# A change to a kernel

A Trainium2 kernel in raw Bass. Each change is traced through the code before it is run; then its result is given, and at the end why.

## The inputs

From the reference program:

~~~python
kernel_name = 'mk_macaron_d1_jaxref_r8_ea59f0'
~~~

The reference program's inputs, by name, type and shape:

~~~text
L0_attn_hidden_states: float32 [8, 256, 256]
L0_attn_in_proj_w: float32 [1408, 256]
L0_attn_conv_w: float32 [512, 1, 4]
L0_attn_conv_b: float32 [512]
L0_attn_dt_proj_w: float32 [512, 128]
L0_attn_dt_proj_b: float32 [512]
L0_attn_A_log: float32 [512, 16]
L0_attn_D_param: float32 [512]
L0_attn_out_proj_w: float32 [256, 512]
L0_attn_ln1_w: float32 [256]
L0_attn_ln2_w: float32 [256]
L0_attn_gate_w: float32 [1024, 256]
L0_attn_up_w: float32 [1024, 256]
L0_attn_down_w: float32 [256, 1024]
L0_ffn_gate_w: float32 [256, 32]
L0_ffn_wg: float32 [32, 256, 96]
L0_ffn_wu: float32 [32, 256, 96]
L0_ffn_wd: float32 [32, 96, 256]
L0_ffn_sg: float32 [256, 192]
L0_ffn_su: float32 [256, 192]
L0_ffn_sd: float32 [192, 256]
~~~

## The kernel

This version passes the check below. Parts that the changes do not touch are left out, as marked.

~~~python
import concourse.bass as bass
from concourse import mybir
from contextlib import ExitStack
P = 128
SEQ, BATCH, DM = 256, 8, 256
KC = DM // P
EXPERTS, FEXP, TOPK, FSH = 32, 96, 6, 192
DI, NST, DXB, RANK, TAPS = 512, 16, 128, 128, 4
JC = DI // P
INTER = 1024
EPS = 1e-5
ROUTED = EXPERTS * FEXP // P
FFN_CHUNKS = ROUTED + -(-FSH // P)
MLP_CHUNKS = INTER // P
PARTS = 3
TT = SEQ // P
# ... lines 17 to 24 stand in the diff
    **{f"mg{i}": {"load_paced": 1, f"mlp_gu{i}": 16} for i in range(MSLOTS)},
    **{f"md{i}": {"load_paced": 1, f"mlp_down{i}": 16} for i in range(MSLOTS)},
# ... lines 27 to 39 stand in the diff
    "r0": {"r_base": 1},
    "n1c": {"side_filled": 1, "centered": 1, "squared": 1},
    "n1r": {"squared": 1},
# ... lines 43 to 58 left out
    **{name: {"c_filled": 1, "scanned": 1, "read_out": 1, "y_sum": sums}
       for name, sums in (("unit_first", 0), ("unit", 1), ("unit_last", 3))},
# ... lines 61 to 63 left out
STARTS = {"x2_free": 16}
def kind_of(item):
    if item[0] == "n1":
# ... lines 67 to 72 stand in the diff
        return "x_first"
    if item[0] == "unit":
        return {0: "unit_first", PAIRS - 1: "unit_last"}.get(item[1] % PAIRS, "unit")
    return item[0]
def items_of(t):
    first, mamba, mlp, second = (0 <= t - lag < BATCH for lag in range(4))
# ... lines 79 to 81 left out
    hand = ([("hx", "f1")] if first else []) + ([("hx", "f2")] if second else [])
    hand += ([("rt2", "f1")] if first else []) + ([("rt2", "f2")] if second else [])
    keep = [("keep",)] if second else []
    keep += [("load",)] if following else []
    norms = [("n1", "lnA"), ("n2", "lnA"), ("n1", "rms1"), ("n2", "rms1")] if mamba else []
    project = ([("split", 0), ("x", 0), ("split", 1), ("x", 1), ("z", 0), ("split", 2), ("z", 1),
                ("dt", 0), ("dt", 1), ("sp",), ("sp_dt",), ("sp_x",), ("y0",)] if mamba else [])
    units = [(k, u) for u in range(UNITS) for k in ("ub", "unit")] if mamba else []
    last = [("yz",), ("outp",), ("n1", "rms2"), ("n2", "rms2")] if mamba else []
    r0 = ([("r0",)] if mamba else []) + ([("again",)] if first else [])
# ... lines 92 to 98 stand in the diff
    if not mlp:
# ... lines 100 to 107 stand in the diff
          "yz": 3.9, "outp": 3, "g": 1.3, "u": 1.3, "down": 1.7, "gum": 1.7, "cmb": 0.2}
SHORT = {"n1": 3, "n2": 8.0, "split": 2.25, "x": 5, "z": 3,
          "dt": 3, "sp": 3, "sp_dt": 3, "sp_x": 2, "y0": 2,
# ... lines 111 to 116 stand in the diff
        for it in items:
            out.append(at)
            at += length.get(it, length.get(it[0], 0.1))
        return [x / at for x in out]
    both = [(x, 0, i, it) for i, (x, it) in enumerate(zip(starts(heavy), heavy))]
    both += [(x, 1, i, it) for i, (x, it) in enumerate(zip(starts(light), light))]
    return [b[3] for b in sorted(both, key=lambda b: b[:3])]
def mlp_items():
    out = []
    for p in range(MLP_CHUNKS + 2):
        if p < MLP_CHUNKS:
            out.append(("gum", "mlp", p))
            if p + MSLOTS < MLP_CHUNKS:
                out.append(("mg", p + MSLOTS))
        if p >= 2:
            out.append(("down", "mlp", p - 2))
# ... lines 133 to 150 stand in the diff
       "r0": 0, "yz": 0}
LATE = {"centered", "normed", "gated", "hidden", "weighted", "residual", "x_hi", "x_split", "kept",
        "r_base", "routing", "comb_ready", "z_done", "padded", "conv", "x_done", "part_rest",
        "part_lo", "dt_fix", "dtx", "y_init", "decay_zero", "driven", "scanned", "read_out",
        "y_gated", "mixed", "y_sum", "w_split", "load_paced"} | {
            f"mlp_{w}{i}" for w in ("gu", "down") for i in range(MSLOTS)}
def late_order(items):
    out, held, left = [], None, 0
    for it in items:
# ... lines 160 to 168 left out
    return out + ([held] if held is not None else [])
USES = {
    "side": {"n1c": [("centered", 1)], "n2c": [("logged", 1)],
# ... lines 172 to 183 stand in the diff
        self.steps, self.loop_at = steps, loop_at
        self.before, self.base = [], []
        self.uses = {pool: [] for pool in USES}
        total = dict(STARTS)
        for n, items in enumerate(steps):
            self.base.append(dict(total))
            local, at, mine = {}, {it: {} for it in items}, {pool: [] for pool in USES}
# ... lines 191 to 210 left out
def macaron_kernel(nc, d):
# ... lines 212 to 216 left out
    TURNS = BATCH - 1 - 3
    spans = [(0 if t < BATCH else SEQ, 2 * SEQ if t >= 3 else SEQ) for t in times]
    led = Ledger(steps, TURNS, LOOP)
    ctx = ExitStack()
    with ctx:
        def sb(name, shape, dt=F32):
# ... lines 223 to 229 stand in the diff
        w_in = sb("w_in", [P, KC, PROJ])
        w_dt = sb("w_dt", [P, DI])
        w_out = sb("w_out", [P, JC, DM])
        vecs = sb("vecs", [P, JC, 3 + TAPS])
        lnw = sb("lnw", [P, 2, KC])
        a_neg = sb("a_neg", [P, JC, NST])
        mean_w = sb("mean_w", [P, P])
# ... lines 237 to 243 stand in the diff
        x1 = sb("x1", [P, KC, SEQ])
        hn = sb("hn", [P, KC, SEQ])
# ... lines 246 to 249 left out
              "f2": sb("xc_f2", [P, KC, SEQ])}
        x_hi = sb("x_hi", [P, KC, 2 * SEQ], F32R)
# ... lines 252 to 257 stand in the diff
        sq = sb("sq", [P, KC, SEQ])
        rstd = sb("rstd", [P, SEQ])
        hid = [sb(f"hid{i}", [P, 2 * SEQ]) for i in range(HSLOTS)]
# ... lines 261 to 263 left out
        dtx = sb("dtx", [P, JC, SEQ])
# ... lines 265 to 268 left out
        ring = sb("ring", [P, 4, 2, SEQ])
# ... lines 270 to 277 left out
        decay = [decays[:, i, :, :] for i in range(2)]
# ... lines 279 to 283 left out
        e_sc = sb("e_sc", [P, TT, EXPERTS])
        cm = sb("cm", [P, TT, EXPERTS])
        pace = sb("pace", [P, 1])
        pool_pace = sb("pool_pace", [P, 1])
# ... lines 288 to 294 stand in the diff
        sem = {s: ctx.enter_context(nc.semaphore(s)) for s in names}
        w_mean = ctx.enter_context(nc.semaphore("w_mean"))
# ... lines 297 to 299 left out
        w_ffn = [ctx.enter_context(nc.semaphore(f"w_ffn{i}")) for i in range(4)]
# ... lines 301 to 303 left out
        SLICES = [(0, 2), (2, 8), (8, 16), (16, FFN_CHUNKS)]
        block = ctx.enter_context(nc.Block())
        class Step:
# ... lines 307 to 316 left out
            def count(self, s, item, k, back=0):
                return self.value(s, led.base[self.n].get(s, 0) + self.at[item].get(s, 0) + k - back)
            def prior(self, s):
                v = led.base[self.n].get(s, 0)
                return self.value(s, v) if v else None
# ... lines 322 to 324 left out
            def side_of(self, item, w=0):
                return side[self.use("side", item, w) % SIDES]
            def gub_of(self, item):
                return gub[self.use("gub", item) % GUBS]
            def last_use(self, pool, item, w=0):
                mine, back = led.uses[pool][self.n], BANKS[pool]
                local = self.use(pool, item, w)
                if local >= back:
                    it, _, s, k = mine[local - back]
                    it = (ENDED_BY.get(it[0], it[0]),) + it[1:]
                    return [(s, self.count(s, it, k))]
                ends = {u[2] for u in mine[-back:]} if self.n == LOOP else set()
                n = self.n - 1
                while n > 0 and len(led.uses[pool][n]) < back:
                    n -= 1
                ends |= {u[2] for u in led.uses[pool][n][-back:]} if n >= 0 else set()
                return [(s, self.prior(s)) for s in sorted(ends)]
# ... lines 342 to 353 left out
        def pair(b):
            return b[:, :].rearrange("p (h s) -> p h s", h=2)
        def twice(ap):
            return ap.unsqueeze(1).broadcast_to([P, 2, SEQ])
        @block.sync
        def _(sp):
# ... lines 360 to 366 stand in the diff
                    if (least := s.prior("centered")) is not None:
                        sp.wait_ge(sem["centered"], least)
                    sp.dma_start(xin[:], d["x"][s.t() + 1]).then_inc(sem["x_loaded"], 16)
                    if s.n == 0:
# ... lines 371 to 386 stand in the diff
                            sp.wait_ge(sem["c_filled"], least)
                    sp.wait_ge(sem["part_lo"], s.count("part_lo", it, 1))
                    for q in range(4):
                        for a in range(PARTS):
# ... lines 391 to 397 left out
                            sp.dma_start(dst, src).then_inc(sem["stacked"], 16)
                if it[0] == "again":
                    if ("r0",) in s.at:
                        sp.wait_ge(sem["r_base"], s.count("r_base", ("r0",), 1))
                    sp.dma_start(x1[:], d["x"][s.t()]).then_inc(sem["x_again"], 16)
                if it[0] == "store":
                    sp.wait_ge(sem["residual"], s.count("residual", ("end", "f2"), KC))
                    sp.dma_start(d["out"][s.t() - 3], x2kept[:]).then_inc(sem["x2_free"], 16)
            walk(sp, do)
            sp.wait_ge(sem["x2_free"], STARTS["x2_free"] + 16 * BATCH)
        @block.tensor
        def _(pe):
            mm = nc.tensor.matmul
# ... lines 411 to 423 left out
            def do(s, it):
                kind = it[0]
                if kind == "g":
                    c = it[2]
                    if c == 0:
# ... lines 429 to 435 stand in the diff
                elif kind == "u":
                    for over, least in s.last_use("gub", it):
                        pe.wait_ge(sem[over], least)
                    glu_half(s, it, 1).then_inc(sem["u_filled"], 1)
                elif kind == "gum":
                    c = it[2]
                    if c == 0:
                        pe.wait_ge(sem["normed"], s.prior("normed"))
                    landed = f"mlp_gu{c % MSLOTS}"
                    if c < MSLOTS:
                        pe.wait_ge(sem[landed], s.prior(landed))
                    else:
                        pe.wait_ge(sem[landed], s.count(landed, ("mg", c), 16))
                    for over, least in s.last_use("gub", it):
                        pe.wait_ge(sem[over], least)
# ... lines 451 to 456 left out
                elif kind == "cmb":
                    c = it[2]
                    a, b = spans[s.n]
                    if c == 0:
# ... lines 461 to 469 stand in the diff
                    mlp = call == "mlp"
                    a, b = (0, SEQ) if mlp else spans[s.n]
                    if c == 0 and (least := s.count("residual", it, 0)) is not None:
                        pe.wait_ge(sem["residual"], least)
                    if not mlp and c < ROUTED:
                        pe.wait_ge(sem["weighted"], s.count("weighted", ("by_comb", call, c), 1))
# ... lines 476 to 481 stand in the diff
                            pe.wait_ge(sem[landed], s.prior(landed))
                        else:
                            pe.wait_ge(sem[landed], s.count(landed, ("md", c), 16))
                    h = hid[c % HSLOTS]
                    for k in range(KC):
                        w = wm_down[c % MSLOTS][:, k, :] if mlp else w_down[:, c, k * P:(k + 1) * P]
# ... lines 488 to 490 left out
                elif kind_of(it) == "n1c":
# ... lines 492 to 499 left out
                    for over, least in s.last_use("side", it):
                        pe.wait_ge(sem[over], least)
# ... lines 502 to 505 left out
                elif kind == "n2":
                    pe.wait_ge(sem["squared"], s.count("squared", ("n1", it[1]), 1))
                    for over, least in s.last_use("side", it):
                        pe.wait_ge(sem[over], least)
# ... lines 510 to 513 left out
                elif kind == "rt1":
# ... lines 515 to 518 left out
                    for over, least in s.last_use("side", it):
                        pe.wait_ge(sem[over], least)
# ... lines 521 to 527 left out
                elif kind == "rt2":
                    if s.n == 1:
                        pe.wait_ge(consts, 16 * 4)
                    pe.wait_ge(sem["routing"], s.prior("routing"))
                    for over, least in s.last_use("side", it):
                        pe.wait_ge(sem[over], least)
# ... lines 534 to 538 left out
                elif kind in ("z", "x", "split"):
# ... lines 540 to 547 left out
                    at = {"z": 2 * it[1] * P, "x": DI + 2 * it[1] * P,
# ... lines 549 to 555 left out
                elif kind == "dt":
                    pe.wait_ge(sem["part_hi"], s.count("part_hi", ("split", 0), 2))
                    for over, least in s.last_use("side", it):
                        pe.wait_ge(sem[over], least)
# ... lines 560 to 565 left out
                elif kind in ("ub", "unit"):
                    u = it[1]
                    j, p = u // PAIRS, u % PAIRS
                    if kind == "ub" and u == 0:
                        pe.wait_ge(sem["stacked"], s.count("stacked", ("split", 2), 16 * 4 * PARTS))
                    for over, least in s.last_use("side", it):
                        pe.wait_ge(sem[over], least)
# ... lines 573 to 581 left out
                    last.then_inc(sem["b_filled" if kind == "ub" else "c_filled"], 1)
                elif kind == "outp":
                    pe.wait_ge(sem["y_gated"], s.count("y_gated", ("yz",), 1))
                    for over, least in s.last_use("side", it):
                        pe.wait_ge(sem[over], least)
# ... lines 587 to 594 left out
        def _(act):
            A = nc.scalar.activation
            act.wait_ge(w_small, 16 * 4)
            A(a_neg[:], a_neg[:], ACT.Exp).then_inc(a_exp, 1)
            act.wait_ge(zeroed, 3)
            def do(s, it):
# ... lines 601 to 615 stand in the diff
                    filled = "m_filled" if kind == "gum" else "g_filled"
                    act.wait_ge(sem[filled], s.count(filled, it, 1))
                    if (least := s.count("down_done", ("down",) + it[1:], 1,
                                         back=HSLOTS if c >= 2 else 2)) is not None:
                        act.wait_ge(sem["down_done"], least)
                    A(hid[c % HSLOTS][:, a:b], s.gub_of(it)[:, a:b], ACT.Tanh,
                      scale=0.5).then_inc(sem["tanh_done"], 1)
                elif kind == "n1":
# ... lines 624 to 630 left out
                    A(sq[:], src[:], ACT.Square).then_inc(sem["squared"], 1)
                elif kind == "n2":
# ... lines 633 to 636 left out
                    A(rstd[:], rstd[:], ACT.Exp, scale=-0.5).then_inc(sem["rstd"], 1)
# ... lines 638 to 649 left out
                elif kind == "x":
                    act.wait_ge(sem["side_filled"], s.count("side_filled", it, 1))
                    if it[1] == 0 and (least := s.prior("y_sum")) is not None:
                        act.wait_ge(sem["y_sum"], least)
                    if (least := s.count("conv", it, 0)) is not None:
                        act.wait_ge(sem["conv"], least)
                    A(xpad[:, :, TAPS - 1:], pair(s.side_of(it)), ACT.Copy).then_inc(sem["x_padded"], 1)
                    act.wait_ge(sem["conv"], s.count("conv", it, 2 * TAPS))
                    act.wait_ge(sem["part_lo"], s.count("part_lo", ("split", it[1]), 1))
                    if (least := s.count("x_done", it, 0)) is not None:
                        act.wait_ge(sem["x_done"], least)
                    A(tmp[:], xs[:, 2 * it[1]:2 * it[1] + 2, :], ACT.Tanh).then_inc(sem["x_tanh"], 1)
                elif kind == "split":
                    act.wait_ge(sem["side_filled"], s.count("side_filled", it, 1))
                    if it[1] == 0 and (least := s.prior("scanned")) is not None:
                        act.wait_ge(sem["scanned"], least)
                    if it[1] == 0 and (least := s.prior("y_sum")) is not None:
                        act.wait_ge(sem["y_sum"], least)
# ... lines 668 to 670 left out
                    if it[1] == 0:
                        A(dtr, b[:, 1, :], ACT.Copy).then_inc(sem["part_hi"], 1)
                        A(parts[:, 0, 0, :], b[:, 0, :], ACT.Copy).then_inc(sem["part_hi"], 1)
                        act.wait_ge(sem["part_rest"], s.count("part_rest", it, 1))
                        A(parts[:, 1, 0, :], tmp[:, 0, :], ACT.Copy).then_inc(sem["part_mid"], 1)
                    else:
                        for h in range(2):
                            A(parts[:, 0, h, :], b[:, h, :], ACT.Copy).then_inc(sem["part_hi"], 1)
                        act.wait_ge(sem["part_rest"], s.count("part_rest", it, 1))
                        A(parts[:, 1, :, :], tmp[:], ACT.Copy).then_inc(sem["part_mid"], 1)
                elif kind == "dt":
                    act.wait_ge(sem["side_filled"], s.count("side_filled", it, 1))
                    if it[1] == 0:
                        act.wait_ge(sem["conv"], s.count("conv", ("x", 1), 2 * TAPS))
                        if (least := s.prior("y_sum")) is not None:
                            act.wait_ge(sem["y_sum"], least)
                        if (least := s.prior("decay")) is not None:
                            act.wait_ge(sem["decay"], least)
                    b = pair(s.side_of(it))
                    for h in range(2):
                        j = 2 * it[1] + h
                        A(ubuf[:, j, :], b[:, h, :], ACT.Abs, bias=vecs[:, j, 1:2]).then_inc(sem["dt_pre"], 1)
                        A(dts[:, j, :], b[:, h, :], ACT.Relu, bias=vecs[:, j, 1:2]).then_inc(sem["dt_pre"], 1)
                    act.wait_ge(sem["dt_pre"], s.count("dt_pre", it, 4))
                    u = ubuf[:, 2 * it[1]:2 * it[1] + 2, :]
                    A(u, u, ACT.Exp, scale=-1.0).then_inc(sem["dt_exp"], 1)
                elif kind == "sp":
                    act.wait_ge(sem["dt_exp"], s.count("dt_exp", ("dt", 1), 1))
                    act.wait_ge(sem["x_done"], s.count("x_done", ("x", 1), 1))
                    A(lbuf, ubuf, ACT.Ln, bias=1.0).then_inc(sem["dt_ln"], 1)
                elif kind == "ub":
                    u = it[1]
                    j, p = u // PAIRS, u % PAIRS
                    if u == 0:
                        act.wait_ge(sem["dt_fix"], s.count("dt_fix", ("sp_dt",), 2))
                        if s.n == 2:
                            act.wait_ge(a_ready, 1)
                    if u < 2:
                        act.wait_ge(sem["stacked"], s.count("stacked", ("split", 2), 16 * 4 * PARTS))
                        act.wait_ge(sem["decay_zero"], s.count("decay_zero", ("sp",), 2))
                    if (least := s.count("scanned", it, 1, back=2)) is not None:
                        act.wait_ge(sem["scanned"], least)
                    for h in range(2):
                        n = 2 * p + h
                        A(decay[u % 2][:, h, 1:SEQ], dts[:, j, 1:SEQ], ACT.Exp,
                          scale=a_neg[:, j, n:n + 1]).then_inc(sem["decay"], 1)
            walk(act, do)
        @block.vector
        def _(dve):
# ... lines 720 to 726 left out
            v.tensor_scalar(a_neg[:], a_neg[:], -1.0, None, ALU.mult).then_inc(a_ready, 1)
            v.tensor_copy(sc[:, :, EXPERTS:SCW], marks[:]).then_inc(a_ready, 1)
            v.tensor_scalar(vecs[:, :, 2:], vecs[:, :, 2:], 0.5, None, ALU.mult).then_inc(a_ready, 1)
            dve.wait_ge(a_ready, 3)
            def do(s, it):
                kind = it[0]
                if kind == "gum":
                    h, b = hid[it[2] % HSLOTS][:, 0:SEQ], s.gub_of(it)
                    dve.wait_ge(sem["tanh_done"], s.count("tanh_done", it, 1))
# ... lines 736 to 742 stand in the diff
                    if kind == "by_g":
                        of = ("g", "ff", c)
# ... lines 745 to 759 stand in the diff
                    dve.wait_ge(sem["down_done"], s.count("down_done", last, 1))
                    a = SEQ if call == "f2" else 0
                    src, dst, scale = {"f1": (x1, x1, 0.25), "mlp": (res, x2, 0.5),
                                       "f2": (x2kept, x2kept, 0.25)}[call]
                    if call == "mlp" and ("keep",) in s.at:
                        dve.wait_ge(sem["kept"], s.count("kept", ("keep",), 1))
                    if call == "f1":
                        dve.wait_ge(sem["x_again"], s.count("x_again", ("again",), 16))
                    for k in range(KC):
                        v.scalar_tensor_tensor(dst[:, k, :], acc[k][:, a:a + SEQ], scale, src[:, k, :],
                                               ALU.mult, ALU.add).then_inc(sem["residual"], 1)
# ... lines 771 to 776 left out
                elif kind == "keep":
                    dve.wait_ge(sem["x2_free"], s.prior("x2_free"))
                    v.tensor_copy(x2kept[:], x2[:]).then_inc(sem["kept"], 1)
# ... lines 780 to 790 left out
                elif kind == "n2":
                    dve.wait_ge(sem["rstd"], s.count("rstd", it, 1))
                    if it[1] in ("rms1", "rms2"):
                        dst = rn if it[1] == "rms1" else xn_mlp
                        i = 0 if it[1] == "rms1" else 1
                        if it[1] == "rms1" and (least := s.prior("decay")) is not None:
                            dve.wait_ge(sem["decay"], least)
                        for k in range(KC):
                            v.scalar_tensor_tensor(dst[:, k, :], hn[:, k, :], lnw[:, i, k:k + 1], rstd[:],
                                                   ALU.mult, ALU.mult).then_inc(sem["normed"], 1)
                    else:
                        dst = {"ln1": xc["f1"], "ln2": xc["f2"], "lnA": hn}[it[1]]
                        v.tensor_tensor(dst[:], dst[:], twice(rstd[:, :]), ALU.mult).then_inc(sem["normed"], 1)
                elif kind == "rt1":
                    route(s, it)
# ... lines 806 to 811 stand in the diff
                    j = 2 * it[1]
                    dve.wait_ge(sem["z_tanh"], s.count("z_tanh", it, 1))
                    v.scalar_tensor_tensor(z2[:, j:j + 2, :], z2[:, j:j + 2, :], 1.0, pair(s.side_of(it)),
                                           ALU.add, ALU.mult).then_inc(sem["z_done"], 1)
                elif kind == "x":
                    if it[1] == 0:
                        if (least := s.prior("y_sum")) is not None:
                            dve.wait_ge(sem["y_sum"], least)
# ... lines 820 to 839 left out
                    v.scalar_tensor_tensor(o, tmp[:], 1.0, o, ALU.add, ALU.mult).then_inc(sem["x_done"], 1)
                elif kind == "split":
                    if it[1] == 0 and (least := s.prior("y_sum")) is not None:
                        dve.wait_ge(sem["y_sum"], least)
# ... lines 844 to 851 left out
                    v.tensor_tensor(parts[:, 2, 0:n, :], tmp[:, 0:n, :], parts[:, 1, 0:n, :],
                                    ALU.subtract).then_inc(sem["part_lo"], 1)
                elif kind == "sp":
                    dve.wait_ge(sem["stacked"], s.count("stacked", ("split", 2), 16 * 4 * PARTS))
                    for i in range(2):
                        v.memset(decay[i][:, :, 0:1], 0.0).then_inc(sem["decay_zero"], 1)
                    dve.wait_ge(sem["dt_exp"], s.count("dt_exp", ("dt", 1), 1))
                    if (least := s.prior("driven")) is not None:
                        dve.wait_ge(sem["driven"], least)
                    v.tensor_scalar(dtx[:], ubuf, 1.0, -1.0, ALU.add, ALU.add).then_inc(sem["dt_fix"], 1)
                    dve.wait_ge(sem["dt_fix"], s.count("dt_fix", it, 1))
                    v.tensor_tensor(dtx[:], ubuf, dtx[:], ALU.subtract).then_inc(sem["dt_fix"], 1)
                elif kind == "sp_dt":
                    dve.wait_ge(sem["dt_fix"], s.count("dt_fix", ("sp",), 2))
                    dve.wait_ge(sem["dt_ln"], s.count("dt_ln", ("sp",), 1))
                    v.tensor_tensor(dtx[:], dtx[:], lbuf, ALU.add).then_inc(sem["dt_fix"], 1)
                    dve.wait_ge(sem["dt_fix"], s.count("dt_fix", it, 1))
                    v.tensor_tensor(dts[:], dtx[:], dts[:], ALU.add).then_inc(sem["dt_fix"], 1)
                elif kind == "sp_x":
                    dve.wait_ge(sem["dt_fix"], s.count("dt_fix", ("sp_dt",), 2))
                    dve.wait_ge(sem["x_done"], s.count("x_done", ("x", 1), 1))
                    v.tensor_tensor(dtx[:], dts[:], xs[:], ALU.mult).then_inc(sem["dtx"], 1)
                elif kind == "y0":
                    dve.wait_ge(sem["dtx"], s.count("dtx", ("sp_x",), 1))
                    for j in range(JC):
                        v.tensor_scalar(y[:, j, :], xs[:, j, :], vecs[:, j, 0:1], None,
                                        ALU.mult).then_inc(sem["y_init"], 1)
# ... lines 879 to 900 stand in the diff
                    v.tensor_tensor(w, w, pair(s.side_of(it)), ALU.mult).then_inc(sem["read_out"], 1)
                elif kind == "yz":
                    dve.wait_ge(sem["y_sum"], s.count("y_sum", ("unit", UNITS - 1), 3))
                    dve.wait_ge(sem["z_done"], s.count("z_done", ("z", 1), 1))
                    v.tensor_tensor(y[:], y[:], z2[:], ALU.mult).then_inc(sem["y_gated"], 1)
                elif kind == "outp":
# ... lines 907 to 909 left out
                    v.scalar_tensor_tensor(hn[:], b, 0.5, hn[:], ALU.mult, ALU.add).then_inc(sem["mixed"], 1)
                    v.scalar_tensor_tensor(res[:], b, 0.5, res[:], ALU.mult, ALU.add).then_inc(sem["mixed"], 1)
# ... lines 912 to 956 left out
        def _(pool):
            def do(s, it):
                if it[0] in ("mg", "md", "mgn", "mdn"):
                    c, gu = it[1], it[0][1] == "g"
                    signal, user = ("m_filled", "gum") if gu else ("down_done", "down")
                    if it[0][-1] != "n":
                        pool.wait_ge(sem[signal], s.count(signal, (user, "mlp", c - MSLOTS), 1))
# ... lines 964 to 969 left out
                    if gu:
                        pool.dma_start(wm_gu[c % MSLOTS][:], d["w_mlp"][c, :, 0:2 * KC]).then_inc(
                            sem[f"mlp_gu{c % MSLOTS}"], 16)
                    else:
                        pool.dma_start(wm_down[c % MSLOTS][:], d["w_mlp"][c, :, 2 * KC:3 * KC]).then_inc(
                            sem[f"mlp_down{c % MSLOTS}"], 16)
# ... lines 976 to 983 stand in the diff
                    add = nc.gpsimd.tensor_tensor
                    pool.wait_ge(sem["read_out"], s.count("read_out", it, 1))
                    if p == 1:
                        if j:
                            pool.wait_ge(sem["y_sum"], s.count("y_sum", it, 0))
                        add(ysum, ring[:, (u - 1) % 3], ring[:, u % 3], ALU.add).then_inc(sem["y_sum"], 1)
                    else:
                        pool.wait_ge(sem["y_sum"], s.count("y_sum", it, 0))
                        add(ysum, ysum, ring[:, u % 3], ALU.add).then_inc(sem["y_sum"], 1)
                    if p == PAIRS - 1:
                        pool.wait_ge(sem["y_sum"], s.count("y_sum", it, 1))
                        add(ysum[:, 0], ysum[:, 0], ysum[:, 1], ALU.add).then_inc(sem["y_sum"], 1)
                        if j == 0:
                            pool.wait_ge(sem["y_init"], s.count("y_init", ("y0",), JC))
                        pool.wait_ge(sem["y_sum"], s.count("y_sum", it, 2))
                        add(y[:, j], y[:, j], ysum[:, 0], ALU.add).then_inc(sem["y_sum"], 1)
            walk(pool, do, late=True)
def kernel(**inputs):
# ... lines 1002 to 1006 left out
    g = {k.removeprefix("L0_"): np.asarray(v) for k, v in inputs.items()}
    c = np.ascontiguousarray
    def feat(a):
        return c(a.reshape(a.shape[0] // P, P, a.shape[1]).transpose(1, 0, 2))
# ... lines 1011 to 1022 stand in the diff
    w_mlp = np.concatenate([hidden_chunks(g["attn_gate_w"]), hidden_chunks(g["attn_up_w"]),
                            g["attn_down_w"].T.reshape(MLP_CHUNKS, P, KC, P)], axis=2)
    win = g["attn_in_proj_w"]
    zr = np.arange(DI)
# ... lines 1027 to 1033 left out
    cr = np.concatenate([(DI + 2 * DXB + (8 * j + hd) * NST + 4 * q + n4).ravel() for j in range(JC)])
    order = np.concatenate([zr, xr, br, dr, cr])
    w_in = feat(c(win[order].T))
    vecs = np.concatenate([g["attn_D_param"][:, None], g["attn_dt_proj_b"][:, None],
                           g["attn_conv_b"][:, None], g["attn_conv_w"][:, 0, :]], axis=1)
    lnw = np.stack([g["attn_ln1_w"], g["attn_ln2_w"]])
# ... lines 1040 to 1047 stand in the diff
        "x": xt, "w_gu": w_gu, "w_down": down, "w_mlp": w_mlp,
        "w_router": feat(g["ffn_gate_w"]), "w_in": w_in, "w_dt": c(g["attn_dt_proj_w"].T),
        "w_out": feat(c(g["attn_out_proj_w"].T)),
        "vecs": feat(vecs), "lnw": c(lnw.reshape(2, KC, P).transpose(2, 0, 1)),
        "a_log": feat(g["attn_A_log"]),
        "mean_w": np.full((P, P), 1.0 / DM, np.float32), "ident": np.eye(P).astype(bf),
# ... lines 1054 to 1064 left out
~~~

## The check

Each version is built for the chip and then run in the instruction-level simulator with its race detector on. The run must end, and the outputs must be finite and agree with the reference within bounds. A version can fail by a data race, a semaphore race, a deadlock, NaN or inf, wrong values, a read of memory that it has not written, or a refusal by the build. The simulator fills memory that was never written with NaN and refuses most reads of bytes that still belong to an earlier tile.

## Change 1, to the kernel above

~~~diff
--- before.py
+++ after.py
@@ -17,8 +17,10 @@
 PAIRS = NST // 2
 UNITS = JC * PAIRS
 SCW = EXPERTS + 2
-WSLOTS, MSLOTS, HSLOTS = 3, 3, 3
-SIDES, GUBS = 2, 3
+WSLOTS, MSLOTS, HSLOTS = 8, 3, 4
+SIDES, GUBS = 3, 3
+TRIPLES, CSLOTS = ROUTED // 3, 3
+RAWS, WAHEAD = 3, 3
 GROWS = {
     "load": {"x_loaded": 16},
     "store": {"x2_free": 16},
@@ -27,13 +29,16 @@
     "again": {"x_again": 16},
     "hx": {"x_hi": 1, "x_split": 1},
     "keep": {"kept": 1},
+    **{f"raw{i}": {f"w_raw{i}": 16} for i in range(RAWS)},
     "ws": {"w_hi": 1, "w_split": 1},
+    **{f"keep_w{i}": {f"w_kept{i}": 16} for i in range(WSLOTS)},
+    **{f"wl{i}": {f"w_back{i}": 16} for i in range(WSLOTS)},
     "g": {"g_filled": 1, "tanh_done": 1},
     "by_g": {"gated": 1},
     "u": {"u_filled": 1},
     "by_u": {"hidden": 1},
     "gum": {"m_filled": 1, "tanh_done": 1, "gated": 1, "hidden": 1},
-    "cmb": {"comb_filled": 1},
+    "cmb": {"comb_filled": 1, "comb_copied": 1},
     "by_comb": {"weighted": 1},
     "down": {"down_done": 1},
     "end": {"residual": KC},
@@ -67,6 +72,12 @@
         return "n1r" if item[1] in ("rms1", "rms2") else "n1c"
     if item[0] == "n2":
         return "n2r" if item[1] in ("rms1", "rms2") else "n2c"
+    if item[0] in ("wl", "wln"):
+        return f"wl{item[1] % WSLOTS}"
+    if item[0] == "raw":
+        return f"raw{item[1] % RAWS}"
+    if item[0] == "keep_w":
+        return f"keep_w{item[1] % WSLOTS}"
     if item[0] in ("mg", "md", "mgn", "mdn"):
         return f"{item[0][:2]}{item[1] % MSLOTS}"
     if item == ("x", 0):
@@ -92,7 +103,7 @@
     ln2 = [("n1", "ln2"), ("n2", "ln2"), ("rt1", "f2")] if mlp else []
     ln1 = [("n1", "ln1"), ("n2", "ln1"), ("rt1", "f1")] if following else []
     ahead = [(k, c) for c in range(MSLOTS) for k in ("mgn", "mdn")] if 0 <= t + 1 - 2 < BATCH else []
-    ff = ffn_items(first, second)
+    ff = ffn_items(t, first, second)
     along = norms + project
     length = LENGTH if first and second else SHORT
     scan = r0 + (merge(units, ln2 + ln1, length) if units else ln2 + ln1) + last
@@ -100,8 +111,8 @@
         return hand + keep + merge(ff[:-TAIL], along + scan, length) + ahead + ff[-TAIL:]
     if not mamba:
         return hand + keep + mlp_items() + ahead + merge(ff[:-TAIL], scan, length) + ff[-TAIL:]
-    heavy = mlp_items() + ahead + ff[WSLOTS:]
-    return hand + ff[:WSLOTS] + heavy[:6] + keep + merge(heavy[6:-TAIL], along + scan, length) + heavy[-TAIL:]
+    heavy = mlp_items() + ahead + ff
+    return hand + heavy[:6] + keep + merge(heavy[6:-TAIL], along + scan, length) + heavy[-TAIL:]
 LENGTH = {"n1": 3, "n2": 5, "split": 2.25, "x": 10.0, "z": 3,
           "dt": 3, "sp": 3, "sp_dt": 3, "sp_x": 2, "y0": 2,
           "ub": 2, "unit": 2, ("unit", UNITS - 1): 8, "rt1": 8,
@@ -111,6 +122,7 @@
           "ub": 2, "unit": 2, ("unit", UNITS - 1): 8, "rt1": 8,
           "yz": 3.9, "outp": 3, "g": 1.3, "u": 1.3, "down": 1.7, "gum": 1.7, "cmb": 0.2}
 TAIL = 6
+DLAG = 3
 def merge(heavy, light, length):
     def starts(items):
         at, out = 0.0, []
@@ -133,18 +145,31 @@
             if p - 2 + MSLOTS < MLP_CHUNKS:
                 out.append(("md", p - 2 + MSLOTS))
     return out + [("end", "mlp")]
-def ffn_items(first, second):
+def last_in(slot):
+    return slot + (FFN_CHUNKS - 1 - slot) // WSLOTS * WSLOTS
+def ffn_items(t, first, second):
     if not (first or second):
         return []
-    out = [("ws", c) for c in range(WSLOTS)]
-    for p in range(FFN_CHUNKS + 2):
+    splits, more = t == 0, t + 1 < BATCH + 3
+    out = []
+    if splits:
+        out += [("raw", c) for c in range(RAWS)] + [("ws", c) for c in range(WAHEAD)]
+    for p in range(FFN_CHUNKS + DLAG):
         now, before = p < FFN_CHUNKS, 1 <= p <= FFN_CHUNKS
+        out += [("cmb", "ff", p // 3)] if p < ROUTED and p % 3 == 0 else []
         out += [("g", "ff", p)] if now else []
         out += [("by_u", "ff", p - 1)] if before else []
-        out += [("down", "ff", p - 2)] if p >= 2 else []
-        out += [("cmb", "ff", p - 1), ("by_comb", "ff", p - 1)] if 1 <= p <= ROUTED else []
+        out += [("by_comb", "ff", p - 1)] if 1 <= p <= ROUTED else []
+        out += [("down", "ff", p - DLAG)] if p >= DLAG else []
         out += [("by_g", "ff", p), ("u", "ff", p)] if now else []
-        out += [("ws", p + WSLOTS)] if p + WSLOTS < FFN_CHUNKS else []
+        if splits:
+            out += [("keep_w", p)] if now else []
+            out += [("raw", p + RAWS)] if p + RAWS < FFN_CHUNKS else []
+            out += [("ws", p + WAHEAD)] if p + WAHEAD < FFN_CHUNKS else []
+        elif p + WSLOTS < FFN_CHUNKS:
+            out += [("wl", p + WSLOTS)]
+        if now and more and p == last_in(p % WSLOTS):
+            out += [("wln", p % WSLOTS)]
     return out + ([("end", "f1")] if first else []) + ([("end", "f2"), ("store",)] if second else [])
 LAG = {"n1": 0, "n2": 3, "split": 0, "x": 0, "z": 1, "dt": 0, "sp": 1, "sp_dt": 0,
        "sp_x": 0, "y0": 0, "ub": 0, "unit": 1, "rt1": 3, "outp": 4,
@@ -172,12 +197,13 @@
              "n2r": [("logged", 1)], "rt1": [("rt_exp", 1)], "rt2": [("comb_ready", 1)],
              "z": [("z_done", 1)], "x": [("x_padded", 1)],
              "x_first": [("x_padded", 1)], "split": [("part_rest", 1)],
-             "dt": [("dt_pre", 4)], "ub": [("driven", 1)],
+             "dt": [("dt_pre", 4)], "ub": [("scanned", 1)],
              **{name: [("read_out", 1)] for name in ("unit_first", "unit", "unit_last")},
+             "cmb": [("comb_copied", 1)],
              "outp": [("mixed", 2)]},
     "gub": {"g": [("gated", 1)], "u": [("hidden", 1)], "gum": [("hidden", 1)]},
 }
-ENDED_BY = {"g": "by_g", "u": "by_u"}
+ENDED_BY = {"g": "by_g", "u": "by_u", "ub": "unit"}
 BANKS = {"side": SIDES, "gub": GUBS}
 class Ledger:
     def __init__(self, steps, turns, loop_at):
@@ -223,7 +249,8 @@
             return ctx.enter_context(nc.sbuf_tensor(name, shape, dt))
         def bank(name):
             return ctx.enter_context(nc.psum_tensor(name, [P, 512], F32))
-        w_gu = sb("w_gu", [P, FFN_CHUNKS, 2, KC, P])
+        w_halves = nc.dram_tensor("w_halves", [FFN_CHUNKS, P, 2, 2, KC, P], F32R, kind="Internal").ap()
+        w_raw = [sb(f"w_raw{i}", [P, 2, KC, P]) for i in range(RAWS)]
         w_down = sb("w_down", [P, FFN_CHUNKS, DM])
         w_router = sb("w_router", [P, KC, EXPERTS])
         PROJ = 2 * DI + DI + DXB + RANK
@@ -237,7 +264,7 @@
         eps_col = sb("eps_col", [P, 1])
         marks = sb("marks", [P, TT, 2])
         ident = sb("ident", [P, P], BF16)
-        sel_e = sb("sel_e", [PARTS * EXPERTS, ROUTED * P], BF16)
+        sel_e = sb("sel_e", [PARTS * EXPERTS, TRIPLES * P], BF16)
         sel_b = sb("sel_b", [PARTS * 32, NST * P], BF16)
         sel_c = sb("sel_c", [PARTS * 32, 4 * P], BF16)
         xin = sb("xin", [P, KC, SEQ])
@@ -252,6 +279,7 @@
         x_lo = sb("x_lo", [P, KC, 2 * SEQ], F32R)
         xn_mlp = sb("xn_mlp", [P, KC, SEQ])
         comb = sb("comb", [PARTS * EXPERTS, 2 * SEQ], BF16)
+        weight = [sb(f"weight{i}", [P, 2 * SEQ]) for i in range(CSLOTS)]
         wr = [sb(f"wr{i}", [P, 2, 2, KC, P], F32R) for i in range(WSLOTS)]
         wm_gu = [sb(f"wm_gu{i}", [P, 2 * KC, P]) for i in range(MSLOTS)]
         wm_down = [sb(f"wm_down{i}", [P, KC, P]) for i in range(MSLOTS)]
@@ -288,7 +316,6 @@
         csum = sb("csum", [P, TT])
         c3 = {call: sb(f"c3_{call}", [P, TT, PARTS * EXPERTS], BF16) for call in ("f1", "f2")}
         gub = [bank(f"gub{i}") for i in range(GUBS)]
-        cmb = bank("cmb")
         acc = [bank(f"acc{i}") for i in range(KC)]
         side = [bank(f"side{i}") for i in range(SIDES)]
         names = sorted({s for g in GROWS.values() for s in g})
@@ -360,7 +387,6 @@
             sp.dma_start(mean_w[:], d["mean_w"]).then_inc(w_mean, 16)
             def ffn_slice(i):
                 lo, hi = SLICES[i]
-                sp.dma_start(w_gu[:, lo:hi], d["w_gu"][:, lo:hi]).then_inc(w_ffn[i], 16)
                 sp.dma_start(w_down[:, lo:hi, :], d["w_down"][:, lo:hi, :]).then_inc(w_ffn[i], 16)
             def do(s, it):
                 if it[0] == "load":
@@ -371,16 +397,32 @@
                         for name, t in (("w_router", w_router), ("vecs", vecs), ("lnw", lnw),
                                         ("a_log", a_neg)):
                             sp.dma_start(t[:], d[name]).then_inc(w_small, 16)
-                        ffn_slice(0)
                         for name, t in (("ident", ident), ("sel_e", sel_e), ("sel_b", sel_b),
                                         ("sel_c", sel_c)):
                             sp.dma_start(t[:], d[name]).then_inc(consts, 16)
-                        ffn_slice(1)
-                    if s.n == 1:
-                        ffn_slice(2)
-                        ffn_slice(3)
+                if it[0] == "raw":
+                    c = it[1]
+                    if c >= RAWS:
+                        sp.wait_ge(sem["w_split"], s.count("w_split", ("ws", c - RAWS), 1))
+                    sp.dma_start(w_raw[c % RAWS][:], d["w_gu"][c]).then_inc(sem[f"w_raw{c % RAWS}"], 16)
+                    for i, (lo, hi) in enumerate(SLICES):
+                        if c == max(lo, RAWS - 1):
+                            ffn_slice(i)
+                    if c == FFN_CHUNKS - 4:
                         for name, t in (("w_in", w_in), ("w_dt", w_dt), ("w_out", w_out)):
                             sp.dma_start(t[:], d[name]).then_inc(w_mamba, 16)
+                if it[0] == "keep_w":
+                    c = it[1]
+                    sp.wait_ge(sem["w_split"], s.count("w_split", ("ws", c), 1))
+                    sp.dma_start(w_halves[c], wr[c % WSLOTS][:]).then_inc(sem[f"w_kept{c % WSLOTS}"], 16)
+                if it[0] in ("wl", "wln"):
+                    c = it[1]
+                    i = c % WSLOTS
+                    before = c - WSLOTS if it[0] == "wl" else last_in(i)
+                    sp.wait_ge(sem["u_filled"], s.count("u_filled", ("u", "ff", before), 1))
+                    if s.n <= 2:
+                        sp.wait_ge(sem[f"w_kept{i}"], 16 * (last_in(i) // WSLOTS + 1))
+                    sp.dma_start(wr[i][:], w_halves[c]).then_inc(sem[f"w_back{i}"], 16)
                 if it[0] == "split":
                     if it[1] == 0:
                         if (least := s.prior("c_filled")) is not None:
@@ -429,7 +471,13 @@
                         for call in ("f1", "f2"):
                             if ("hx", call) in s.at:
                                 pe.wait_ge(sem["x_split"], s.count("x_split", ("hx", call), 1))
-                    pe.wait_ge(sem["w_split"], s.count("w_split", ("ws", c), 1))
+                    back = f"w_back{c % WSLOTS}"
+                    if ("ws", c) in s.at:
+                        pe.wait_ge(sem["w_split"], s.count("w_split", ("ws", c), 1))
+                    elif c < WSLOTS:
+                        pe.wait_ge(sem[back], s.prior(back))
+                    else:
+                        pe.wait_ge(sem[back], s.count(back, ("wl", c), 16))
                     for over, least in s.last_use("gub", it):
                         pe.wait_ge(sem[over], least)
                     glu_half(s, it, 0).then_inc(sem["g_filled"], 1)
@@ -461,9 +509,9 @@
                         for call in ("f1", "f2"):
                             if ("rt2", call) in s.at:
                                 pe.wait_ge(sem["comb_ready"], s.count("comb_ready", ("rt2", call), 1))
-                    if (least := s.count("weighted", ("by_comb",) + it[1:], 1, back=1)) is not None:
-                        pe.wait_ge(sem["weighted"], least)
-                    mm(cmb[:, a:b], sel_e[:, c * P:(c + 1) * P], comb[:, a:b],
+                    for over, least in s.last_use("side", it):
+                        pe.wait_ge(sem[over], least)
+                    mm(s.side_of(it)[:, a:b], sel_e[:, c * P:(c + 1) * P], comb[:, a:b],
                        start=True, stop=True).then_inc(sem["comb_filled"], 1)
                 elif kind == "down":
                     _, call, c = it
@@ -476,6 +524,10 @@
                     else:
                         of = ("gum" if mlp else "by_u", call, c)
                         pe.wait_ge(sem["hidden"], s.count("hidden", of, 1))
+                    if s.n == 1:
+                        for i, (lo, hi) in enumerate(SLICES):
+                            if c == lo:
+                                pe.wait_ge(w_ffn[i], 16)
                     if mlp:
                         landed = f"mlp_down{c % MSLOTS}"
                         if c < MSLOTS:
@@ -601,15 +653,23 @@
                 kind = it[0]
                 if kind == "ws":
                     c = it[1]
-                    if s.n == 1:
-                        for i, (lo, hi) in enumerate(SLICES):
-                            if c == lo:
-                                act.wait_ge(w_ffn[i], 32)
+                    raw, kept = f"w_raw{c % RAWS}", f"w_kept{c % WSLOTS}"
+                    act.wait_ge(sem[raw], s.count(raw, ("raw", c), 16))
                     if c >= WSLOTS:
                         act.wait_ge(sem["u_filled"], s.count("u_filled", ("u", "ff", c - WSLOTS), 1))
-                    elif (least := s.prior("u_filled")) is not None:
-                        act.wait_ge(sem["u_filled"], least)
-                    A(wr[c % WSLOTS][:, 0], w_gu[:, c], ACT.Copy).then_inc(sem["w_hi"], 1)
+                        act.wait_ge(sem[kept], s.count(kept, ("keep_w", c - WSLOTS), 16))
+                    A(wr[c % WSLOTS][:, 0], w_raw[c % RAWS][:], ACT.Copy).then_inc(sem["w_hi"], 1)
+                elif kind == "cmb":
+                    c = it[2]
+                    a, b = spans[s.n]
+                    act.wait_ge(sem["comb_filled"], s.count("comb_filled", it, 1))
+                    if c >= CSLOTS:
+                        of = ("by_comb", "ff", 3 * (c - CSLOTS) + 2)
+                        act.wait_ge(sem["weighted"], s.count("weighted", of, 1))
+                    elif (least := s.prior("weighted")) is not None:
+                        act.wait_ge(sem["weighted"], least)
+                    A(weight[c % CSLOTS][:, a:b], s.side_of(it)[:, a:b], ACT.Copy).then_inc(
+                        sem["comb_copied"], 1)
                 elif kind in ("g", "gum"):
                     c = it[2]
                     a, b = (0, SEQ) if kind == "gum" else spans[s.n]
@@ -736,7 +796,7 @@
                     v.scalar_tensor_tensor(h, h, 1.0, b[:, 0:SEQ], ALU.add, ALU.mult).then_inc(sem["gated"], 1)
                     dve.wait_ge(sem["gated"], s.count("gated", it, 1))
                     v.tensor_tensor(h, h, b[:, SEQ:2 * SEQ], ALU.mult).then_inc(sem["hidden"], 1)
-                elif kind in ("by_g", "by_u", "by_comb"):
+                elif kind in ("by_g", "by_u"):
                     c = it[2]
                     a, b = spans[s.n]
                     h = hid[c % HSLOTS][:, a:b]
@@ -745,15 +805,11 @@
                         dve.wait_ge(sem["tanh_done"], s.count("tanh_done", of, 1))
                         v.scalar_tensor_tensor(h, h, 1.0, s.gub_of(of)[:, a:b], ALU.add,
                                                ALU.mult).then_inc(sem["gated"], 1)
-                    elif kind == "by_u":
+                    else:
                         of = ("u", "ff", c)
                         dve.wait_ge(sem["gated"], s.count("gated", ("by_g", "ff", c), 1))
                         dve.wait_ge(sem["u_filled"], s.count("u_filled", of, 1))
                         v.tensor_tensor(h, h, s.gub_of(of)[:, a:b], ALU.mult).then_inc(sem["hidden"], 1)
-                    else:
-                        dve.wait_ge(sem["hidden"], s.count("hidden", ("by_u", "ff", c), 1))
-                        dve.wait_ge(sem["comb_filled"], s.count("comb_filled", ("cmb", "ff", c), 1))
-                        v.tensor_tensor(h, h, cmb[:, a:b], ALU.mult).then_inc(sem["weighted"], 1)
                 elif kind == "end":
                     call = it[1]
                     last = ("down", "mlp", MLP_CHUNKS - 1) if call == "mlp" else ("down", "ff", FFN_CHUNKS - 1)
@@ -806,6 +862,8 @@
                 elif kind == "rt2":
                     dve.wait_ge(sem["side_filled"], s.count("side_filled", it, 1))
                     a = 0 if it[1] == "f1" else SEQ
+                    if (least := s.prior("comb_filled")) is not None:
+                        dve.wait_ge(sem["comb_filled"], least)
                     v.tensor_copy(comb[:, a:a + SEQ], s.side_of(it)[:, :].bitcast(BF16)[0:PARTS * EXPERTS, 0:SEQ]
                                   ).then_inc(sem["comb_ready"], 1)
                 elif kind == "z":
@@ -879,22 +937,22 @@
                 elif kind == "ub":
                     u = it[1]
                     j = u // PAIRS
-                    w = ring[:, u % 3, :, :]
                     if u == 0:
                         dve.wait_ge(sem["dtx"], s.count("dtx", ("sp_x",), 1))
-                    if u >= 3:
-                        by = u - 3 if (u - 3) % PAIRS else u - 2
-                        dve.wait_ge(sem["y_sum"], s.count("y_sum", ("unit", by), 1))
                     dve.wait_ge(sem["b_filled"], s.count("b_filled", it, 1))
-                    v.tensor_tensor(w, twice(dtx[:, j, :]), pair(s.side_of(it)),
-                                    ALU.mult).then_inc(sem["driven"], 1)
+                    b = pair(s.side_of(it))
+                    v.tensor_tensor(b, twice(dtx[:, j, :]), b, ALU.mult).then_inc(sem["driven"], 1)
                 elif kind == "unit":
                     u = it[1]
                     w = ring[:, u % 3, :, :]
                     dve.wait_ge(sem["decay"], s.count("decay", ("ub", u), 2))
                     dve.wait_ge(sem["driven"], s.count("driven", ("ub", u), 1))
-                    wf = w.rearrange("p h s -> p (h s)")
-                    v.tensor_tensor_scan(wf, decay[u % 2][:, :, :].rearrange("p h s -> p (h s)"), wf,
+                    if u >= 3:
+                        by = u - 3 if (u - 3) % PAIRS else u - 2
+                        dve.wait_ge(sem["y_sum"], s.count("y_sum", ("unit", by), 1))
+                    v.tensor_tensor_scan(w.rearrange("p h s -> p (h s)"),
+                                         decay[u % 2][:, :, :].rearrange("p h s -> p (h s)"),
+                                         s.side_of(("ub", u))[:, :],
                                          0.0, ALU.mult, ALU.add).then_inc(sem["scanned"], 1)
                     dve.wait_ge(sem["c_filled"], s.count("c_filled", it, 1))
                     dve.wait_ge(sem["scanned"], s.count("scanned", it, 1))
@@ -976,8 +1034,16 @@
                 if it[0] == "ws":
                     w = wr[it[1] % WSLOTS]
                     pool.wait_ge(sem["w_hi"], s.count("w_hi", it, 1))
-                    nc.gpsimd.tensor_tensor(w[:, 1], w_gu[:, it[1]], w[:, 0].bitcast(F32),
+                    nc.gpsimd.tensor_tensor(w[:, 1], w_raw[it[1] % RAWS][:], w[:, 0].bitcast(F32),
                                             ALU.subtract).then_inc(sem["w_split"], 1)
+                if it[0] == "by_comb":
+                    c = it[2]
+                    a, b = spans[s.n]
+                    h = hid[c % HSLOTS][:, a:b]
+                    pool.wait_ge(sem["hidden"], s.count("hidden", ("by_u", "ff", c), 1))
+                    pool.wait_ge(sem["comb_copied"], s.count("comb_copied", ("cmb", "ff", c // 3), 1))
+                    nc.gpsimd.tensor_tensor(h, h, weight[c // 3 % CSLOTS][:, a:b],
+                                            ALU.mult).then_inc(sem["weighted"], 1)
                 if it[0] == "unit" and it[1] % PAIRS:
                     u = it[1]
                     j, p = u // PAIRS, u % PAIRS
@@ -1011,12 +1077,14 @@
     x = g["attn_hidden_states"]
     xt = c(x.reshape(BATCH, SEQ, KC, P).transpose(0, 3, 2, 1))
     pad = FFN_CHUNKS * P - EXPERTS * FEXP - FSH
+    def by_quarter(a):
+        return a.reshape(TRIPLES, 4, 3, 32, -1).transpose(0, 2, 1, 3, 4).reshape(EXPERTS * FEXP, -1)
     def columns(experts, shared):
-        w = np.concatenate([experts.transpose(1, 0, 2).reshape(DM, -1), shared,
+        w = np.concatenate([by_quarter(experts.transpose(0, 2, 1)).T, shared,
                             np.zeros((DM, pad), np.float32)], axis=1)
-        return w.reshape(KC, P, FFN_CHUNKS, P).transpose(1, 2, 0, 3)
+        return w.reshape(KC, P, FFN_CHUNKS, P).transpose(2, 1, 0, 3)
     w_gu = np.stack([columns(g["ffn_wg"], g["ffn_sg"]), columns(g["ffn_wu"], g["ffn_su"])], axis=2)
-    down = feat(np.concatenate([g["ffn_wd"].reshape(EXPERTS * FEXP, DM), g["ffn_sd"],
+    down = feat(np.concatenate([by_quarter(g["ffn_wd"]), g["ffn_sd"],
                                 np.zeros((pad, DM), np.float32)]))
     def hidden_chunks(w):
         return w.reshape(MLP_CHUNKS, P, KC, P).transpose(0, 3, 2, 1)
@@ -1040,8 +1108,8 @@
     bf = ml_dtypes.bfloat16
     m = np.arange(P)
     k96 = np.arange(PARTS * 32)[:, None] % 32
-    f = np.arange(ROUTED * P)[None, :]
-    sel_e = (k96 == f // FEXP).astype(bf)
+    f = np.arange(TRIPLES * P)[None, :]
+    sel_e = (k96 == f // 32).astype(bf)
     sel_b = np.concatenate([(k96 == (m[None] // 64) * NST + n) for n in range(NST)], 1).astype(bf)
     sel_c = np.concatenate([(k96 == (m[None] // NST) * 4 + n) for n in range(4)], 1).astype(bf)
     arrays = {
~~~

### Trace

1. Inventory in diff order.
   - Constants: WSLOTS 3→8, HSLOTS 3→4, SIDES 2→3; new TRIPLES=8, CSLOTS=3, RAWS=3, WAHEAD=3, DLAG=3.
   - GROWS and `kind_of`: `w_raw*`, `w_kept*`, `w_back*`, `comb_copied`.
   - `items_of`/`ffn_items`: `ws`, `raw`, `keep_w` only at t=0; `wl`/`wln` reloads; one `cmb` per three chunks; `down` lags by 3.
   - USES: `ub` is released by `scanned` of its `unit`; `cmb` joins pool `side`.
   - Memory: `w_gu` leaves SBUF; DRAM `w_halves`, `w_raw`, `weight` arrive; `sel_e` shrinks; bank `cmb` goes.
   - SP: weight traffic. PE: `w_back` and `w_ffn` waits, `cmb` into side. ACT: `ws` from raw, copy of `cmb`. DVE: `by_comb` leaves, `rt2` gains a wait, `ub` works in PSUM. Pool: `by_comb`.
   - Host: `by_quarter`, `w_gu` layout, `sel_e`.

2. Space. PSUM was 3+1+2+2 = 8 banks and is now 3 gub + 2 acc + 3 side = 8. SBUF per partition: `w_gu` −53248, `w_raw` +6144, `weight` +6144, five `wr` slots +20480, `hid` +2048, `sel_e` −4096. The net is −22528 bytes, so space shrinks.

3. Host layout. `columns` gives (KC,P,26,P) transposed by (2,1,0,3), so [26,P,KC,P]; the stack on axis 2 gives [26,P,2,KC,P]. `d["w_gu"][c]` therefore matches `w_raw` [P,2,KC,P]. `by_quarter` maps expert 4·tr+q and feature 32·third+r to chunk 3·tr+third, partition 32q+r. `sel_e` has `k96 == f // 32`; at f = 128·tr+32q+r that is 4·tr+q, the same expert. `ffn_wd` gets the same permutation. All three chunks of a triple share one multiplier, as `c // 3` assumes. Values agree.

4. Raw ring at t=0. `raw` c≥3 waits `w_split` of `ws` c−3, the last reader of the slot (Pool, after ACT's `w_hi`). Raw 0..2 write fresh slots. Each semaphore has one DMA in flight, because `w_split` c−3 implies that its raw landed. `ws` 8 waits `u_filled` of u 0 and `w_kept0` ≥ 16 for keep_w 0, so both the PE read and the DMA read of slot 0 are over. List order at p=5: keep_w 5, raw 8, ws 8; each wait names an earlier item.

5. Reloads. `wln` i waits `u_filled` of `last_in(i)`: 24 and 25 for slots 0 and 1, 18..23 for the rest. The literal wait is 16·(24//8+1)=64 for slot 0 and 16·(18//8+1)=48 for slot 2. Slot 0 keeps chunks 0, 8, 16, 24, four DMAs; slot 2 keeps 2, 10, 18, three. Both totals are exact. Does a step-2 `wl` read `w_halves[c]` before it lands? c lies in the same slot, so the full count covers it. The DMA page of the Trainium skill says queues do not order a read after a write and only the full semaphore does; these waits supply it. Later steps follow them in SP program order. PE waits `prior(back)` for c<8 and `count(back, ("wl", c), 16)` after. `more` is false only at t=10, where nothing reads on.

6. Down weights. Slices are issued at c == max(lo, 2): slices 0 and 1 at raw 2, then raw 8 and 16. PE at n=1 waits `w_ffn[i]` ≥ 16 at down 0, 2, 8, 16, one DMA each. `w_in`, `w_dt` and `w_out` go out at raw 22 in step 1, and mamba starts in step 2. The `consts` wait in `rt2` at n=1 precedes `cmb`, since `hand` comes first.

7. `hid` with four slots. The tanh wait is down count +1−4 for c≥2 and −2 otherwise. After mlp, slots 0..3 were last used by chunks 4..7. With A downs before: c=0 waits A−1, c=1 waits A, c=2 waits A−1, c=3 waits A, which cover 4, 5, 6, 7. After ff, slots 2, 3, 0, 1 held 22, 23, 24, 25; the same values cover 24, 25, 22, 23. In the steady state tanh p needs down p−4, issued in iteration p−1. No early overwrite, no cycle.

8. `cmb` chain. PE writes side, ACT copies to SBUF, Pool multiplies. Pool touches only `hid` and `weight`, so the rule that GpSimd cannot access PSUM is met. ACT cmb 3 reuses `weight0` after by_comb 2 (3·0+2); c<3 waits prior `weighted`. cmb 3 sits at iteration 9 and by_comb 2 at iteration 3, so no wait points forward. `down` c<24 waits `weighted`; by_comb c is in iteration c+1, down c in c+3. The DVE removal took away DVE's old `comb_filled` waits; `rt2` now waits prior `comb_filled`, so `comb` is not overwritten early.

9. Side reuse. Local index restarts each step, and the first three uses wait the priors of the last three uses' semaphores. Does `len(...) < back` with back=3 skip a short step? Every step with n≥1 has eight `cmb` uses; step 0 stops the loop anyway. None is skipped.

10. `ub` in PSUM. DVE multiplies SBUF `dtx` by the bank into the bank, fp32, one PSUM input; the scan reads `decay` from SBUF and one PSUM operand. Both forms are legal by the PSUM page. Within DVE the scan waits `driven`. `ring[u % 3]` is now first written by the scan, where the `y_sum` wait moved: u=3 waits unit 1, u=11 waits unit 9, the adds that read slots 0 and 2.

11. Does holding the bank until `scanned` make a cycle? ub0, unit0, ub1 take banks 0, 1, 2; unit1 takes 0 and waits `scanned` of unit 0, which DVE issues before its `c_filled` wait. ub2 on bank 1 waits `read_out` of unit 0. With a `cmb` inserted, ub1, unit1, cmb, ub2 makes ub2 wait for unit 1's scan. A cycle would need DVE to run ub2 ahead of unit1. The ACT wait `scanned` with `back=2` is right only if two units precede ub2 in DVE's order, so DVE has unit1 first. The body of `late_order` is left out; its printed single `held` item agrees.

12. Weighing. No fault was found. The riskiest new access is the reload of `wr` from `w_halves`, closed by the exact `w_kept` counts and `u_filled`. Next is PE's reuse of the `ub` bank, closed by `scanned`. The remaining doubt is a cycle through omitted ordering code. The forecast is a pass.

Verdict before the run: it passes the check (chance of passing: 77 in 100).

### Result

The version was refused by the build.

~~~text
ValueError: only gpsimd can initiate dmas that cast (dtypes that differ, or float32r to float32r), but attempted to cast in_=AP(tensor=SBTensorHandle(name='wr0', shape=VecI64([128, 2, 2, 2, 128]), dtype=dt.float32r, base_partition=0, manual_sbuf_range=None, manual_base_name=None, donated_from=None), offset=0, ap=[[1024, 128], [512, 2], [256, 2], [128, 2], [1, 128]], const_val=None, runtime_checks=(), dep_tracking_offset=None) to out=AP(tensor=DRamTensorHandle(name='w_halves', shape=VecI64([26, 128, 2, 2, 2, 128]), dtype=dt.float32r, base_partition=0, manual_sbuf_range=None, manual_base_name=None, donated_from=None), offset=0, ap=[[1024, 128], [512, 2], [256, 2], [128, 2], [1, 128]], const_val=None, runtime_checks=(), dep_tracking_offset=None)
  line 385, in macaron_kernel: @block.sync
  line 448, in _: walk(sp, do)
  line 380, in walk: do(s, it)
  line 417, in do: sp.dma_start(w_halves[c], wr[c % WSLOTS][:]).then_inc(sem[f"w_kept{c % WSLOTS}"], 16)
~~~

## Trying a fix

The build refuses a cast: only gpsimd may start a DMA whose dtypes differ or that goes from float32r to float32r. The refused DMA is `sp.dma_start(w_halves[c], wr[c % WSLOTS][:])`, from `wr0` at [128, 2, 2, 2, 128] to `w_halves` at [26, 128, 2, 2, 2, 128], both float32r. The change declared `w_halves` as F32R and put both directions on SP, so the `wl`/`wln` reload has the same slip, behind the first. A repair needs a plain copy outwards and a legal rounded write back. With F32 scratch and a bitcast source, the store stays on SP. The reload, whose destination PE uses as float32r, moves to Pool with its waits.

~~~diff
--- before.py
+++ after.py
@@ -250,5 +250,5 @@
         def bank(name):
             return ctx.enter_context(nc.psum_tensor(name, [P, 512], F32))
-        w_halves = nc.dram_tensor("w_halves", [FFN_CHUNKS, P, 2, 2, KC, P], F32R, kind="Internal").ap()
+        w_halves = nc.dram_tensor("w_halves", [FFN_CHUNKS, P, 2, 2, KC, P], F32, kind="Internal").ap()
         w_raw = [sb(f"w_raw{i}", [P, 2, KC, P]) for i in range(RAWS)]
         w_down = sb("w_down", [P, FFN_CHUNKS, DM])
@@ -415,13 +415,6 @@
                     c = it[1]
                     sp.wait_ge(sem["w_split"], s.count("w_split", ("ws", c), 1))
-                    sp.dma_start(w_halves[c], wr[c % WSLOTS][:]).then_inc(sem[f"w_kept{c % WSLOTS}"], 16)
-                if it[0] in ("wl", "wln"):
-                    c = it[1]
-                    i = c % WSLOTS
-                    before = c - WSLOTS if it[0] == "wl" else last_in(i)
-                    sp.wait_ge(sem["u_filled"], s.count("u_filled", ("u", "ff", before), 1))
-                    if s.n <= 2:
-                        sp.wait_ge(sem[f"w_kept{i}"], 16 * (last_in(i) // WSLOTS + 1))
-                    sp.dma_start(wr[i][:], w_halves[c]).then_inc(sem[f"w_back{i}"], 16)
+                    sp.dma_start(w_halves[c], wr[c % WSLOTS][:].bitcast(F32)).then_inc(
+                        sem[f"w_kept{c % WSLOTS}"], 16)
                 if it[0] == "split":
                     if it[1] == 0:
@@ -1037,4 +1030,12 @@
                     nc.gpsimd.tensor_tensor(w[:, 1], w_raw[it[1] % RAWS][:], w[:, 0].bitcast(F32),
                                             ALU.subtract).then_inc(sem["w_split"], 1)
+                if it[0] in ("wl", "wln"):
+                    c = it[1]
+                    i = c % WSLOTS
+                    before = c - WSLOTS if it[0] == "wl" else last_in(i)
+                    pool.wait_ge(sem["u_filled"], s.count("u_filled", ("u", "ff", before), 1))
+                    if s.n <= 2:
+                        pool.wait_ge(sem[f"w_kept{i}"], 16 * (last_in(i) // WSLOTS + 1))
+                    pool.dma_start(wr[i][:], w_halves[c]).then_inc(sem[f"w_back{i}"], 16)
                 if it[0] == "by_comb":
                     c = it[2]
~~~

The store becomes float32 to float32, and the casting reload starts on gpsimd, where it is allowed. The stored values are already rounded, so rounding them again should change nothing. Counts, `w_kept` totals and memory stay as they were. The new risk is Pool waiting for `u_filled` in its late order; each `u` stands before its reload in the list, so no cycle is expected. Faults behind the early refusal remain possible. Chance of passing: 70 in 100.

The patched version failed with a data race.

~~~text
RaceCondition: Single-core race (core 0)
WRITE(ring) without proper synchronization with prior op READ(ring) which is DVE instruction #377, but this WRITE is only synchronized with DVE instructions through #376.
Prior Instruction I-9828 : DVE TensorTensor wait:S[part_mid]>=6 out=[dt.bfloat16@decays_set+1024:[[2048, 128], [1, 512]]] in=[dt.float32@ring_set+1024:[[2048, 128], [1, 512]], dt.bfloat16@decays_set+512:[[2048, 128], [1, 512]]] op=AluOpType.subtract  update:S[part_lo]++1
Current Instruction I-7205 : ACT Activation wait:S[x_done]>=4 out=[dt.float32@ring_set+1024:[[2048, 128], [1, 1024]]] in=[dt.float32@ring_set:[[2048, 128], [1, 1024]], 1, 1, 0] func=ActivationFunctionType.Ln  update:S[dt_ln]++1
~~~

### A second try, on top of the first

The first cause held: the cast refusal is gone, and a fault it hid shows. DVE #377 is the `part_lo` subtraction of `split` 2, reading `tmp` at `ring_set+1024`; `part_mid` >= 6 is its third split in the second mamba step. ACT's `sp` Ln writes `lbuf` over those bytes, waiting only for `dt_exp` and `x_done`. With SIDES 2, PE's `dt` 1 took the bank of `z` 1 and waited `z_done`, which DVE issues after that `part_lo`. With SIDES 3, and no `cmb` between, the use three back is `split` 2, released by `part_rest`, likely #376. That order was lost. ACT must wait for `part_lo` of `split` 2 itself; `sp` is the overwriting place, as `x` already does for its own `split`.

~~~diff
--- before.py
+++ after.py
@@ -750,4 +750,5 @@
                 elif kind == "sp":
                     act.wait_ge(sem["dt_exp"], s.count("dt_exp", ("dt", 1), 1))
+                    act.wait_ge(sem["part_lo"], s.count("part_lo", ("split", 2), 1))
                     act.wait_ge(sem["x_done"], s.count("x_done", ("x", 1), 1))
                     A(lbuf, ubuf, ACT.Ln, bias=1.0).then_inc(sem["dt_ln"], 1)
~~~

The new wait counts the `part_lo` of `split` 2, so the Ln cannot start before DVE has read `tmp`. DVE's subtraction needs only `part_mid`, which ACT issues at `split` 2, before `sp` in the list, so no cycle arises. No memory or count changes. What remains is another order that the third bank or the new `cmb` uses removed, in left-out lines or in steps after this one. Chance of passing: 72 in 100.

The patched version passed the check.

The run confirms that the casting reload builds on gpsimd and that the wait on `part_lo` closes the race; it was not run on a chip. The patch cures both faults for the check. It gives up the reload on SP: Pool now blocks on `u_filled` in its own stream. The first try's run tested the cast repair without the added wait; no run tested the added wait without the cast repair. That a repair needs "a legal rounded write back" is too strict: a 4-byte copy keeps the bytes that ACT and Pool wrote.

## Why change 1 failed

The rule is in the message and, as the Trainium skill's DMA page has it, a float32r source is read as float32, so a float32r destination always casts; only GpSimd may issue that. Before the change the printed writers of `wr` were the ACT copy and the Pool subtraction, with no DMA.

The second rule: a write over bytes that another engine reads must be ordered after that read, by a wait of its own or through a chain of waits. A wait for `part_rest` does not cover the later `part_lo`, and an order that comes only from a bank's release can be lost when the bank rotation changes.

On a chip. The build refuses this version, so no program exists and nothing reaches a chip.

The trace in hindsight. Step 5 went wrong by omission. It examined `keep_w` and `wl`/`wln` only for counts and order: "Both totals are exact." Step 1 noted "DRAM `w_halves`" without its `F32R`, and step 4 likewise treated `keep_w` only as a wait.

Steps 8 and 10 tested operand legality for Pool and DVE, but no step did so for the new DMAs. The printed `F32R` in the `w_halves` and `wr` declarations, the `sp.dma_start` lines and the DMA page's cast row together showed the refusal. Step 12 named the reload from `w_halves` as riskiest and closed it with semaphore counts, which do not bear on dtype, so its "No fault was found" and its forecast of a pass were wrong.

Step 9 checked the third side bank only for the reuse of the banks themselves. It did not ask which other accesses the two-bank rotation had been ordering. The first try's run showed that the ACT write of `lbuf` in `sp` was not ordered after the `part_lo` read; the patched version gives it its own wait. That the two-bank release of `z` 1 ordered it before is read from the printed bank order, and the order of DVE's items rests on the left-out body of `late_order`. That `lbuf` and `tmp` share bytes stands in left-out lines, but the printed ACT branch of `sp` has no wait for `split` 2.

The byte sum of step 2, the `w_kept` totals of 64 and 48, and the down-count arithmetic of step 7 recount correctly.

To carry over. When a change adds a DMA on SP or ACT, check the dtype of each side as well as the ordering: only GpSimd may issue a casting DMA, and a float32r destination counts as a cast even from a float32r source. When a change adds a bank to a rotation, look for accesses to other memory that the shorter rotation kept in order.
